# A change to a kernel

A Trainium2 kernel in Tile for eight cores. Each change is traced through the code before it is run; then its result is given, and at the end why.

## The inputs

From the reference program:

~~~python
kernel_name = 'mk_early_fusion_d1_tok_img256_7d6ab7'
~~~

The reference program's inputs, by name, type and shape, before any split over the cores:

~~~text
x: bfloat16 [4, 256, 64, 64]
txt: bfloat16 [4, 512, 256]
L0_tok_bases: bfloat16 [256, 3]
L0_tok_W_spline: bfloat16 [256, 768]
L0_tok_b_spline: bfloat16 [256]
L0_tok_W_base: bfloat16 [256, 256]
L0_tok_b_base: bfloat16 [256]
L0_attn_t: bfloat16 [4]
L0_attn_w_qkv: bfloat16 [256, 384]
L0_attn_mem_kv: bfloat16 [2, 4, 32, 4]
L0_attn_w_out: bfloat16 [128, 256]
L0_attn_b_out: bfloat16 [256]
L0_attn_g_out: bfloat16 [256]
L0_attn_g_pre: bfloat16 [256]
L0_ffn_W_ih: bfloat16 [1024, 256]
L0_ffn_W_hh: bfloat16 [1024, 256]
L0_ffn_b_ih: bfloat16 [1024]
L0_ffn_b_hh: bfloat16 [1024]
L0_ffn_W_lin: bfloat16 [2, 256]
L0_ffn_b_lin: bfloat16 [2]
L0_ffn_fw_att: bfloat16 [1, 256]
L0_ffn_bw_att: bfloat16 [1, 256]
~~~

## The kernel

This version passes the check below.

~~~python
import numpy as np
import concourse.bass as bass
import concourse.tile as tile
from concourse import mybir
from concourse.kernels.custom_comms.mesh import tile_mesh_allgather_device
BF = mybir.dt.bfloat16
F32 = mybir.dt.float32
AF = mybir.ActivationFunctionType
OP = mybir.AluOpType
AX = mybir.AxisListType
GROUPS = [list(range(8))]
NT = 19
NC = 146
L = 16
WARM = 24
XONLY = 8
GATE = (4, 5, 0, 1, 2, 3, 6, 7)
GCOL = ((0, 49), (49, 98), (98, 146))
TT0 = 17.8
TTP = 3.04
BT0 = 47.9
BTP = 0.95
CT0 = 68.5
CTS = (0, 2.2, 3.6, 7.6, 11.6, 15.6, 19.6, 25.2, 30.8, 36.4)
XTS = (11.4, 13.2, 15.4, 17.2, 19.4, 21.2, 23.4, 25.2)
HT0 = 27.4
SLOT = 0.93
def input_shard_spec():
    b = ("core_a", "core_b")
    return {"x": (b, None, None, None), "txt": (b, None, None)}
def kernel(tc, ins, outs):
    nc = tc.nc
    out = outs[0]
    V, S, G, PE, SY = nc.vector, nc.scalar, nc.gpsimd, nc.tensor, nc.sync
    from contextlib import ExitStack
    es = ExitStack()
    cst = es.enter_context(tc.sbuf_pool(name="cst", bufs=1))
    gw = es.enter_context(tc.sbuf_pool(name="gw", bufs=2))
    prc_x = ExitStack()
    prc = prc_x.enter_context(tc.sbuf_pool(name="prc", bufs=1))
    pre = ExitStack()
    prp = pre.enter_context(tc.sbuf_pool(name="prp", bufs=1))
    TMP = {"xr", "vc", "rs1", "wsp", "wba", "wqkv_n", "htx", "hx", "wih_n", "whh_n", "wt", "sg", "sgb", "xnT", "vv", "ek", "sgh",
           "wih_p", "gout", "gout16", "bd", "tba", "tb2", "wr", "ma", "bout", "wout"}
    TMC = {"hb", "hy", "qT", "mcat", "n2", "mv2"}
    TML = {"Hs", "Ss", "op", "ev2", "pay2", "ce", "oneb", "kx", "htt", "car", "tot", "kb", "kT", "c1s"}
    late = []
    def T(shape, dt=BF, name=None):
        pool = late[0] if name in TML else prp if name in TMP else prc if name in TMC or name.startswith("x3_") else cst
        return pool.tile(shape, dt, name=name)
    import ml_dtypes
    ident_np = np.eye(128, dtype=np.float32)
    ident_d = nc.inline_tensor(ident_np.astype(ml_dtypes.bfloat16), name="k_ident")
    mask_np = np.zeros((2, 128, 2), dtype=np.float32)
    mask_np[1, :, 0] = 1.0
    mask_np[0, :, 1] = 1.0
    mask_d = nc.inline_tensor(mask_np, name="k_mask")
    ident = T([128, 128], name="ident")
    bas_b = T([128, 2, 3], name="bas_b")
    wsp = T([128, 2, 768], name="wsp")
    wba = T([128, 2, 256], name="wba")
    S.dma_start(out=bas_b[:], in_=ins["L0_tok_bases"].rearrange("(t p) k -> p t k", p=128))
    S.dma_start(out=ident[:], in_=ident_d[:, :])
    S.dma_start(out=wsp[:], in_=ins["L0_tok_W_spline"].rearrange("(t p) k -> p t k", p=128))
    S.dma_start(out=wba[:], in_=ins["L0_tok_W_base"].rearrange("(t p) k -> p t k", p=128))
    pid = SY.partition_id()
    half = pid % 2
    x = ins["x"][0].rearrange("c h w -> c (h w)").rearrange("(t p) n -> p t n", p=128)
    xr = T([128, 2, 2080], name="xr")
    SY.dma_start(out=xr[:, 0, 32:2080], in_=x[:, 0, bass.ds(half * 2048, 2048)])
    SY.dma_start(out=xr[:, :, 0:32], in_=x[:, :, bass.ds((1 - half) * 2048 + 2016, 32)])
    SY.dma_start(out=xr[:, 1, 32:2080], in_=x[:, 1, bass.ds(half * 2048, 2048)])
    tba = T([128, 2, 256], name="tba")
    G.dma_start(out=tba[:, 0, :], in_=ins["L0_tok_b_spline"][:].partition_broadcast(128))
    G.dma_start(out=tba[:, 1, :], in_=ins["L0_tok_b_base"][:].partition_broadcast(128))
    wqkv_n = T([128, 2, 384], name="wqkv_n")
    G.dma_start(out=wqkv_n[:], in_=ins["L0_attn_w_qkv"].rearrange("(t p) k -> p t k", p=128))
    gpre = T([128, 2], name="gpre")
    G.dma_start(out=gpre[:], in_=ins["L0_attn_g_pre"].rearrange("(t p) -> p t", p=128))
    htx = T([128, 2, 256], name="htx")
    txt = ins["txt"][0]
    SY.dma_start(out=htx[:], in_=txt[bass.ds(half * 256, 256), :].rearrange("(u p) e -> p u e", p=128))
    hx = T([64, 256], name="hx")
    SY.dma_start(out=hx[32:64, :], in_=txt[224:256, :])
    memk = T([128, 4], name="memk")
    SY.dma_start(out=memk[:], in_=ins["L0_attn_mem_kv"][0].rearrange("h d n -> (h d) n"))
    memv = T([128, 4], name="memv")
    SY.dma_start(out=memv[:], in_=ins["L0_attn_mem_kv"][1].rearrange("h d n -> (h d) n"))
    mask = T([128, 2], F32, name="mask")
    SY.dma_start(out=mask[:], in_=mask_d[bass.ds(half, 1), :, :].rearrange("o p k -> (o p) k"))
    wout = T([128, 256], name="wout")
    SY.dma_start(out=wout[:], in_=ins["L0_attn_w_out"][:, :])
    gout = T([128, 256], name="gout")
    SY.dma_start(out=gout[:], in_=ins["L0_attn_g_out"][:].partition_broadcast(128))
    bout = T([128, 256], name="bout")
    SY.dma_start(out=bout[:], in_=ins["L0_attn_b_out"][:].partition_broadcast(128))
    wih_n = T([128, 8, 256], name="wih_n")
    SY.dma_start(out=wih_n[:], in_=ins["L0_ffn_W_ih"].rearrange("(t p) k -> p t k", p=128))
    whh_n = T([128, 8, 256], name="whh_n")
    SY.dma_start(out=whh_n[:], in_=ins["L0_ffn_W_hh"].rearrange("(t p) k -> p t k", p=128))
    bihh = T([128, 2, 8], name="bihh")
    SY.dma_start(out=bihh[:, 0, :], in_=ins["L0_ffn_b_ih"].rearrange("(t p) -> p t", p=128))
    SY.dma_start(out=bihh[:, 1, :], in_=ins["L0_ffn_b_hh"].rearrange("(t p) -> p t", p=128))
    wl = T([128, 2, 2], name="wl")
    for l in range(2):
        SY.dma_start(out=wl[:, l, :], in_=ins["L0_ffn_W_lin"][l].rearrange("(t p) -> p t", p=128))
    bl = T([128, 2], name="bl")
    SY.dma_start(out=bl[:], in_=ins["L0_ffn_b_lin"][:].partition_broadcast(128))
    att = T([128, 2, 2], name="att")
    SY.dma_start(out=att[:, 0, :], in_=ins["L0_ffn_fw_att"][0].rearrange("(t p) -> p t", p=128))
    SY.dma_start(out=att[:, 1, :], in_=ins["L0_ffn_bw_att"][0].rearrange("(t p) -> p t", p=128))
    plan = []
    def at(t, fn, *a):
        plan.append((t, len(plan), fn, a))
    ones = T([128, 128], name="ones")
    V.memset(ones[:], 1.0)
    zero = T([128, 512], name="zero")
    V.memset(zero[:], 0.0)
    onec = T([128, 1], name="onec")
    V.memset(onec[:], 1.0)
    nhalf = T([128, 8], F32, name="nhalf")
    V.memset(nhalf[:], -0.5)
    mv = T([128, NT + 1, 2], F32, name="mv")
    bd = T([128, 3, 128], name="bd")
    V.memset(bd[:], 0.0)
    tb2 = T([128, 256], F32, name="tb2")
    at(17.6, lambda: V.tensor_tensor(tb2[:], tba[:, 0, :], tba[:, 1, :], OP.add))
    bas = T([128, 2, 3], F32, name="bas")
    psx = ExitStack()
    ps = psx.enter_context(tc.psum_pool(name="ps", bufs=1))
    def P(tag, shape, bufs, dt=F32):
        return ps.tile(shape, dt, name=tag, tag=tag, bufs=bufs)
    def keep_warm(n):
        wz = P("cx", [128, 512], 1)
        for i in range(n):
            PE.matmul(wz[:], zero[:, 0:128], zero[:], start=True, stop=True, skip_group_check=True)
    at(10.0, keep_warm, 18)
    at(13.0, lambda: V.tensor_copy(out=bas[:], in_=bas_b[:]))
    wt = T([128, 8, 256], name="wt")
    def prep_wt(q):
        pt = P("pt", [128, 2, 256], 2, BF)
        for i in range(2):
            kk = q * 2 + i
            k, ct = kk // 2, kk % 2
            for et in range(2):
                if k < 3:
                    src = wsp[:, et, ct * 384:(ct + 1) * 384].rearrange("p (c k) -> p k c", k=3)[:, k, :]
                else:
                    src = wba[:, et, ct * 128:(ct + 1) * 128]
                PE.transpose(pt[:, i, et * 128:(et + 1) * 128], src, ident[:])
        V.tensor_copy(out=wt[:, q * 2:(q + 1) * 2, :], in_=pt[:])
    for q in range(4):
        at(16.0 + 0.5 * q, prep_wt, q)
    wr = T([128, 2, 384], name="wr")
    gpre32 = T([128, 2], F32, name="gpre32")
    def prep_wr():
        V.tensor_copy(out=gpre32[:], in_=gpre[:])
        for ct in range(2):
            V.tensor_scalar(wr[:, ct, 0:128], wqkv_n[:, ct, 0:128], gpre32[:, ct:ct + 1], None, OP.mult)
            V.tensor_scalar(wr[:, ct, 128:256], wqkv_n[:, ct, 256:384], gpre32[:, ct:ct + 1], None, OP.mult)
            V.tensor_scalar(wr[:, ct, 256:384], wqkv_n[:, ct, 128:256], gpre32[:, ct:ct + 1], None, OP.mult)
    at(19.0, prep_wr)
    sg = T([128, 8, 16, 130], name="sg")
    xv = xr[:].rearrange("p t (c s) -> p t s c", s=16)
    hsc = T([128, 2, NT + 1], F32, name="hsc")
    hb = T([128, NT, 256], name="hb")
    hy = T([128, NT, 256], name="hy")
    xnT = T([128, 2, NT * 128], name="xnT")
    kmx = T([128, 10], F32, name="kmx")
    qT = T([128, NT * 128], name="qT")
    vv = T([128, 18, 132], name="vv")
    V.memset(vv[:, :, 128:129], 1.0)
    wk = pre.enter_context(tc.sbuf_pool(name="wk", bufs=4))
    hrc = {t: hb[:, t, :] for t in range(16)}
    hrc.update({16: htx[:, 0, :], 17: htx[:, 1, :], 18: hx[:, :]})
    def rows(t):
        return 64 if t == 18 else 128
    def bases(a, b):
        for ct in range(2):
            sgb = wk.tile([128, 2, 130], BF, name="sgb")
            S.activation(sgb[:], xv[:, ct, a:b, :], AF.Sigmoid)
            G.tensor_tensor(sg[:, 6 + ct, a:b, :], sgb[:], xv[:, ct, a:b, :], OP.mult)
            for k in range(3):
                S.activation(sg[:, k * 2 + ct, a:b, :], xv[:, ct, a:b, :], AF.Sigmoid, scale=bas[:, ct, k:k + 1])
    st = {}
    def tok_tile(dst, lhs):
        for kk in range(8):
            PE.matmul(dst, lhs(kk), wt[:, kk, :], start=kk == 0, stop=kk == 7)
    def tok(p):
        hp = P("hp", [128, 2, 256], 2)
        for i in range(2):
            tok_tile(hp[:, i, :], lambda kk: sg[:, kk, 2 * p + i, 2:130])
        st["hp", p] = hp
    def tok_out(p):
        V.tensor_tensor(hb[:, 2 * p:2 * p + 2, :], st.pop(("hp", p))[:], tb2[:].unsqueeze(1).to_broadcast([128, 2, 256]), OP.add)
    sgh = T([128, 8, 32], name="sgh")
    def halo_gather():
        G.tensor_copy(out=sgh[:].rearrange("p k (j s) -> p k s j", j=2), in_=sg[:, :, :, 0:2])
    def halo_tok():
        hp = P("hp", [128, 2, 256], 2)
        tok_tile(hp[0:32, 0, :], lambda kk: sgh[:, kk, :])
        st["hp", "h"] = hp
    def halo_out():
        V.tensor_tensor(hx[0:32, :], st.pop(("hp", "h"))[0:32, 0, :], tb2[0:32, :], OP.add)
    vc = T([128, 20], F32, name="vc")
    rs1 = T([128, 20], F32, name="rs1")
    vc2 = T([128, 20], F32, name="vc2")
    s2 = T([128, 20], F32, name="s2")
    def ln_stats(tiles):
        n, t0, r = len(tiles), tiles[0], rows(tiles[0])
        for t in tiles:
            s6 = wk.tile([128, 6], F32, name="st", bufs=8)
            V.bn_stats(out=s6[:r, :], in_=hrc[t])
            V.bn_aggr(out=mv[:r, t, :], in_=s6[:r, :])
        V.tensor_scalar(vc[:r, t0:t0 + n], mv[:r, t0:t0 + n, 1], 3.90625e-32, None, OP.max)
    def ln_pow(tiles):
        n, t0, r = len(tiles), tiles[0], rows(tiles[0])
        G.tensor_tensor(s2[:r, t0:t0 + n], vc[:r, t0:t0 + n], nhalf[:r, 0:n], OP.pow)
    def ln_apply(tiles):
        n, t0, r = len(tiles), tiles[0], rows(tiles[0])
        xs = []
        for i, t in enumerate(tiles):
            xn = wk.tile([128, 256], BF, name="xn", bufs=4)
            V.tensor_scalar(xn[:r, :], hrc[t], mv[:r, t, 0:1], s2[:r, t:t + 1], OP.subtract, OP.mult)
            xs.append(xn)
        st["xn", t0] = xs
    def rs_a(a, b, r):
        V.tensor_scalar(vc2[:r, a:b], mv[:r, a:b, 1], 1e-5, None, OP.add)
    def rs_b(a, b, r):
        G.tensor_tensor(rs1[:r, a:b], vc2[:r, a:b], nhalf[:r, 0:b - a], OP.pow)
    def rs_c(a, b, r):
        V.tensor_scalar(hsc[:r, 0, a:b], rs1[:r, a:b], 1.0, None, OP.add)
        V.scalar_tensor_tensor(hsc[:r, 1, a:b], mv[:r, a:b, 0], -1.0, rs1[:r, a:b], OP.mult, OP.mult)
    def rs_at(t, a, b, r):
        at(t, rs_a, a, b, r)
        at(t + 0.4, rs_b, a, b, r)
        at(t + 0.9 + 0.4 + 0.16 * (b - a), rs_c, a, b, r)
    def ln_tr(tiles):
        t0, r = tiles[0], rows(tiles[0])
        pt = P("pt", [128, 2, 2, 128], 2, BF)
        for i, xn in enumerate(st.pop(("xn", t0))):
            for ct in range(2):
                PE.transpose(pt[:, ct, i, 0:r], xn[:r, ct * 128:(ct + 1) * 128], ident[:r, :r])
        st["pt", t0] = pt
    def ln_out(tiles, on_act):
        t0, r = tiles[0], rows(tiles[0])
        w = r * len(tiles)
        (S.copy if on_act else V.tensor_copy)(out=xnT[:, :, t0 * 128:t0 * 128 + w],
                                              in_=st.pop(("pt", t0))[:].rearrange("p t i c -> p t (i c)")[:, :, 0:w])
    def kmax_mm(p):
        kp = P("kp", [128, 256], 1)
        for ct in range(2):
            PE.matmul(kp[:], wr[:, ct, 256:384], xnT[:, ct, p * 256:p * 256 + 256], start=ct == 0, stop=ct == 1)
        st["kp", p] = kp
    def kmax(p):
        V.tensor_reduce(out=kmx[:, p:p + 1], in_=st.pop(("kp", p))[:], axis=AX.X, op=OP.max)
    def hy_tile(t):
        r = rows(t)
        if t < 8:
            G.tensor_scalar(hy[:r, t, :], hrc[t], hsc[:r, 0, t:t + 1], hsc[:r, 1, t:t + 1], OP.mult, OP.add)
        else:
            S.activation(hy[:r, t, :], hrc[t], AF.Identity, bias=hsc[:r, 1, t:t + 1], scale=hsc[:r, 0, t:t + 1])
    def ln_at(t0, tiles, on_act, p, lag=0.0):
        at(t0, ln_stats, tiles)
        at(t0 + 1.15, ln_pow, tiles)
        at(t0 + 2.05 + lag * 0.49, ln_apply, tiles)
        at(t0 + 2.8 + lag * 0.5, ln_tr, tiles)
        at(t0 + 3.3 + lag * 0.8, ln_out, tiles, on_act)
        if p is not None:
            at(t0 + 3.8 + lag * 0.9, kmax_mm, p)
            at(t0 + 4.3 + lag * 0.6, kmax, p)
    for p in range(8):
        at(15.0 + 2.9 * p, bases, 2 * p, 2 * p + 2)
        b0 = TT0 + TTP * p
        at(b0, tok, p)
        b0 += 3.0
        at(b0, tok_out, p)
        if p < 7:
            at(b0 + 1.1, ln_stats, [2 * p, 2 * p + 1])
            at(b0 + 2.3, ln_pow, [2 * p, 2 * p + 1])
            at(b0 + TTP + 0.6, ln_apply, [2 * p, 2 * p + 1])
            at(b0 + TTP + 1.4, ln_tr, [2 * p, 2 * p + 1])
            at(b0 + TTP + 2.15, ln_out, [2 * p, 2 * p + 1], p >= 6)
            at(b0 + TTP + 2.6, kmax_mm, p)
            at(b0 + TTP * 2 - 0.02 if p < 6 else b0 + TTP + 3.1, kmax, p)
        else:
            ln_at(b0 + 0.7, [14, 15], True, 7)
    ln_at(17.3, [16, 17], False, 8)
    at(42.0, halo_gather)
    at(44.2, halo_tok)
    at(45.4, halo_out)
    ln_at(46.6, [18], True, None)
    rs_at(24.3, 16, 18, 128)
    rs_at(33.4, 0, 6, 128)
    rs_at(41.6, 6, 12, 128)
    rs_at(46.5, 12, 16, 128)
    rs_at(49.6, 18, 19, 64)
    for i, t in enumerate((16, 17, 8, 9)):
        at((42.1, 42.6, 44.6, 45.1)[i], hy_tile, t)
    for i, t in enumerate((10, 11, 12, 13, 18, 14, 15)):
        at(50.5 + 1.9 * i, hy_tile, t)
    for i in range(8):
        at(59.0 + 1.6 * i, hy_tile, i)
    def q_mm(i, tiles):
        r = rows(tiles[0])
        qv = P(("qq", "qv")[i % 2], [128, 2, 256], 1)
        for j, t in enumerate(tiles):
            for ct in range(2):
                PE.matmul(qv[:r, j, 0:128], xnT[:, ct, t * 128:t * 128 + r], wr[:, ct, 0:128], start=ct == 0, stop=ct == 1)
        st["q", i] = qv
    def q_max(i, tiles):
        n, r = len(tiles), rows(tiles[0])
        qm = wk.tile([128, 8], F32, name="qm")
        qsrc = st["q", i][:r, 0:n, 0:128].rearrange("p i (h d) -> p i h d", d=32)
        V.tensor_reduce(out=qm[:r, 0:4 * n].rearrange("p (i h) -> p i h", h=4), in_=qsrc, axis=AX.X, op=OP.max)
        qs = wk.tile([128, 2, 4, 32], BF, name="qs")
        V.tensor_tensor(qs[:r, 0:n], qsrc,
                        qm[:r, 0:4 * n].rearrange("p (i h) -> p i h", h=4).unsqueeze(3).to_broadcast([r, n, 4, 32]), OP.subtract)
        st["q", i] = qs
    def q_exp(i, tiles):
        n, r = len(tiles), rows(tiles[0])
        eq = wk.tile([128, 2, 4, 32], BF, name="eq")
        S.activation(eq[:r, 0:n], st["q", i][:r, 0:n], AF.Exp)
        st["q", i] = eq
    def q_sum(i, tiles):
        n, r = len(tiles), rows(tiles[0])
        qsum = wk.tile([128, 8], F32, name="qsum")
        V.tensor_reduce(out=qsum[:r, 0:4 * n], in_=st["q", i][:r, 0:n].rearrange("p i h d -> p (i h) d"), axis=AX.X, op=OP.add)
        qrec = wk.tile([128, 8], F32, name="qrec")
        V.reciprocal(qrec[:r, 0:4 * n], qsum[:r, 0:4 * n])
        st["qr", i] = qrec
    def q_norm(i, tiles):
        n, r = len(tiles), rows(tiles[0])
        qn = wk.tile([128, 2, 128], BF, name="qn")
        G.tensor_tensor(qn[:r, 0:n].rearrange("p i (h d) -> p (i h) d", d=32), st["q", i][:r, 0:n].rearrange("p i h d -> p (i h) d"),
                        st.pop(("qr", i))[:r, 0:4 * n].unsqueeze(2).to_broadcast([r, 4 * n, 32]), OP.mult)
        st["q", i] = qn
    def q_tr(i, tiles):
        r = rows(tiles[0])
        qtp = P("pt", [128, 256], 2, BF)
        for j, t in enumerate(tiles):
            PE.transpose(qtp[:, j * 128:j * 128 + r], st["q", i][:r, j, :], ident[:r, :r])
        st["q", i] = qtp
    def q_out(i, tiles):
        t0 = tiles[0]
        w = rows(t0) * len(tiles)
        S.copy(out=qT[:, t0 * 128:t0 * 128 + w], in_=st.pop(("q", i))[:, 0:w])
    for i, tiles in enumerate([[16, 17], [8, 9], [10, 11], [0, 1], [2, 3], [4, 5], [18], [6, 7], [12, 13], [14, 15]]):
        b0 = BT0 + (1.0 + 1.9 * i if i < 5 else 9.7 + 1.25 * (i - 5))
        for dt_, fn in ((0, q_mm), (0.6, q_max), (1.6, q_exp), (2.1, q_sum), (2.8, q_norm), (3.7, q_tr), (4.2, q_out)):
            at(b0 + dt_, fn, i, tiles)
    nm3 = T([128, 2], F32, name="nm3")
    ekm = T([128, 4], name="ekm")
    pr2 = T([128, 3, 34], F32, name="pr2")
    mts = T([4, 2, 128], name="mts")
    gout16 = T([128, 256], F32, name="gout16")
    def mem_a():
        V.tensor_reduce(out=pr2[:, 2, 32:33], in_=memk[:], axis=AX.X, op=OP.max)
        V.tensor_scalar(nm3[:, 0:1], pr2[:, 2, 32:33], -1.0, None, OP.mult)
        V.tensor_scalar(gout16[:], gout[:], 16.0, None, OP.mult)
    def mem_b():
        S.activation(ekm[:], memk[:], AF.Exp, bias=nm3[:, 0:1])
    def mem_c():
        V.tensor_reduce(out=pr2[:, 2, 33:34], in_=ekm[:], axis=AX.X, op=OP.add)
        mt = P("pt", [4, 2, 128], 2, BF)
        PE.transpose(mt[:, 0, :], ekm[:], ident[:])
        PE.transpose(mt[:, 1, :], memv[:], ident[:])
        st["mt"] = mt
    def mem_d():
        V.tensor_copy(out=mts[:], in_=st.pop("mt")[:])
    def mem_e():
        cm = P("kp", [128, 128], 1)
        PE.matmul(cm[:], mts[:, 0, :], mts[:, 1, :], start=True, stop=True)
        st["cm"] = cm
    def mem_f():
        cm = st.pop("cm")
        for h in range(4):
            sl = slice(32 * h, 32 * h + 32)
            V.tensor_copy(out=pr2[sl, 2, 0:32], in_=cm[sl, sl])
    for t, fn in ((46.0, mem_a), (48.6, mem_b), (50.0, mem_c), (51.2, mem_d), (52.5, mem_e), (54.0, mem_f)):
        at(t, fn)
    pay = T([128, 34], F32, name="pay")
    mneg = T([128, 1], name="mneg")
    mdg = T([128, 128], name="mdg")
    mneg32 = T([128, 1], F32, name="mneg32")
    ek = T([128, 18, 128], name="ek")
    ev1 = T([128, 8, 34], F32, name="ev1")
    def warm_b():
        wz = P("cx", [128, 512], 1)
        for i in range(10):
            PE.matmul(wz[:, 0:256], zero[:, 0:128], xnT[:, 1, 12 * 128:14 * 128], start=True, stop=True, skip_group_check=True)
    def k_max():
        V.tensor_reduce(out=mneg[:], in_=kmx[:, 0:9], axis=AX.X, op=OP.max, negate=True)
        V.tensor_copy(out=mneg32[:], in_=mneg[:])
        V.tensor_scalar(mdg[:], ident[:], mneg32[:], None, OP.mult)
        V.tensor_scalar(pay[:, 32:33], mneg[:], -1.0, None, OP.mult)
        st["cx"] = P("cx", [128, 130], 1)
    def kv_mm(p):
        kv = P("hp", [128, 2, 256], 2)
        for i in range(2):
            t = 2 * p + i
            for ct in range(2):
                PE.matmul(kv[:, i, :], xnT[:, ct, t * 128:(t + 1) * 128], wr[:, ct, 128:384],
                          start=i == 0 and ct == 0, stop=False, skip_group_check=True)
            PE.matmul(kv[:, i, 128:256], ones[:], mdg[:], start=False, stop=i == 1, skip_group_check=True)
        st["kv", p] = kv
    def kv_act(p):
        kv = st.pop(("kv", p))
        S.activation(ek[:, 2 * p:2 * p + 2, :], kv[:, :, 128:256], AF.Exp)
        (S.copy if p % 4 == 3 else V.tensor_copy)(out=vv[:, 2 * p:2 * p + 2, 0:128], in_=kv[:, :, 0:128])
    def ctx_mm(p):
        cx = st["cx"]
        for t in (2 * p, 2 * p + 1):
            PE.matmul(cx[:, 0:129], ek[:, t, :], vv[:, t, 0:129], start=t == 0, stop=t == 17)
    def ctx_out():
        cx = st.pop("cx")
        for h in range(4):
            sl = slice(32 * h, 32 * h + 32)
            V.tensor_copy(out=pay[sl, 0:32], in_=cx[sl, sl])
        V.tensor_copy(out=pay[:, 33:34], in_=cx[:, 128:129])
        tile_mesh_allgather_device(tc, ev1[:], pay[:], "R p f -> S p R f", replica_groups=GROUPS)
    at(BT0 - 3.0, warm_b)
    at(BT0, k_max)
    for p in range(9):
        b0 = BT0 + 0.6 + BTP * p
        at(b0, kv_mm, p)
        at(b0 + 1.0, kv_act, p)
        at(b0 + 2.0, ctx_mm, p)
    at(BT0 + 0.6 + BTP * 8 + 2.6, ctx_out)
    bsum = T([128, 8], F32, name="bsum")
    wih_p = T([128, 8, 256], name="wih_p")
    w0c = T([128, 8], F32, name="w0c")
    wihT = T([128, 2, 1024], name="wihT")
    whhT = T([128, 2, 1024], name="whhT")
    wlr = T([128, 2, 128], name="wlr")
    thr = T([128, 1], F32, name="thr")
    att32 = T([128, 2, 2], F32, name="att32")
    fmb = T([128, 2], F32, name="fmb")
    dg = T([128, 3, 2, 128], name="dg")
    nbw = T([128, 2], F32, name="nbw")
    def lw_small():
        V.tensor_tensor(bsum[:], bihh[:, 0, :], bihh[:, 1, :], OP.add)
        V.tensor_copy(out=w0c[:], in_=wih_n[:, :, 0])
        V.tensor_tensor(thr[:], bl[:, 0:1], bl[:, 1:2], OP.subtract)
        V.tensor_copy(out=att32[:], in_=att[:])
        V.tensor_tensor(fmb[:], att32[:, 0, :], att32[:, 1, :], OP.subtract)
        V.tensor_scalar(nbw[:], att32[:, 1, :], -1.0, None, OP.mult)
    def lw_sub(j):
        G.tensor_tensor(wih_p[:, j:j + 2, :], wih_n[:, j:j + 2, :], w0c[:, j:j + 2].unsqueeze(2).to_broadcast([128, 2, 256]), OP.subtract)
    def lw_bias():
        V.tensor_copy(out=wih_p[:, :, 0], in_=bsum[:])
    def lw_tr(i):
        src, dst = ((wih_p, wihT), (whh_n, whhT))[i // 4]
        ct, j = (i // 2) % 2, 4 * (i % 2)
        pt = P("pt", [128, 512], 2, BF)
        for n in range(4):
            PE.transpose(pt[:, n * 128:(n + 1) * 128], src[:, j + n, ct * 128:(ct + 1) * 128], ident[:])
        (S.copy if i % 2 else V.tensor_copy)(out=dst[:, ct, j * 128:(j + 4) * 128], in_=pt[:])
    def lw_dg(ct):
        V.tensor_scalar(dg[:, 0, ct, :], ident[:], 2.0, None, OP.mult)
        V.tensor_scalar(dg[:, 1, ct, :], ident[:], att32[:, 0, ct:ct + 1], None, OP.mult)
        V.tensor_scalar(dg[:, 2, ct, :], ident[:], nbw[:, ct:ct + 1], None, OP.mult)
    def lw_lin(ct):
        G.tensor_tensor(wlr[:, ct, :], wl[:, 1, ct:ct + 1].to_broadcast([128, 128]), wl[:, 0, ct:ct + 1].to_broadcast([128, 128]), OP.subtract)
    at(45.9, lw_small)
    for i in range(4):
        at(48.0 + 1.5 * i, lw_sub, 2 * i)
    at(56.0, lw_bias)
    for ct in range(2):
        at(71.0 + 1.3 * ct, lw_lin, ct)
        at(CT0 + 3.3 + ct, lw_dg, ct)
    for i in range(8):
        at(60.3 + 0.8 * i, lw_tr, i)
    def merge_kv():
        pidv = V.partition_id()
        V.tensor_copy(out=pr2[:, 0:2, :], in_=ev1[:, bass.ds((pidv // 2) * 2, 2), :])
        V.tensor_reduce(out=nm3[:, 1:2], in_=pr2[:, :, 32], axis=AX.X, op=OP.max, negate=True)
        a3 = T([128, 3], F32, name="a3")
        S.activation(a3[:], pr2[:, :, 32], AF.Exp, bias=nm3[:, 1:2])
        t3 = T([128, 3], F32, name="t3")
        V.tensor_tensor(t3[:], a3[:], pr2[:, :, 33], OP.mult)
        ssum = T([128, 2], F32, name="ssum")
        V.tensor_reduce(out=ssum[:, 0:1], in_=t3[:], axis=AX.X, op=OP.add)
        V.reciprocal(ssum[:, 1:2], ssum[:, 0:1])
        coef = T([128, 3], F32, name="coef")
        V.tensor_scalar(coef[:], a3[:], ssum[:, 1:2], 32.0 ** -0.5, OP.mult, OP.mult)
        cm2 = T([128, 32], F32, name="cm2")
        V.tensor_scalar(cm2[:], pr2[:, 2, 0:32], coef[:, 2:3], None, OP.mult)
        V.scalar_tensor_tensor(cm2[:], pr2[:, 1, 0:32], coef[:, 1:2], cm2[:], OP.mult, OP.add)
        for h in range(4):
            sl = slice(32 * h, 32 * h + 32)
            V.scalar_tensor_tensor(bd[sl, 0, sl], pr2[sl, 0, 0:32], coef[sl, 0:1], cm2[sl, :], OP.mult, OP.add)
        bt = P("pt", [128, 128], 2, BF)
        PE.transpose(bt[:], bd[:, 0, :], ident[:])
        V.tensor_copy(out=bd[:, 1, :], in_=bt[:])
        mp = P("hp", [128, 256], 2)
        PE.matmul(mp[:], bd[:, 1, :], wout[:], start=True, stop=True)
        V.scalar_tensor_tensor(mcat[:, 0:256], bout[:], 0.25, mp[:], OP.mult, OP.add)
        V.tensor_tensor(mcat[:, 256:512], mcat[:, 0:256], gout16[:], OP.mult)
    mcat = T([128, 512], name="mcat")
    at(CT0 - 2.0, merge_kv)
    h2 = T([128, NT, 256], name="h2")
    x3T = T([128, 16, 2, 148], name="x3T")
    n2 = T([128, 20], F32, name="n2")
    x3s = [T([128, 256], name=f"x3_{i}") for i in range(6)]
    for i in range(6):
        V.memset(x3s[i][:, 0:1], 1.0)
    mv2 = T([128, NT + 1, 2], F32, name="mv2")
    NG = len(GCOL)
    lpx = ExitStack()
    gp = []
    pools = {}
    def switch():
        psx.close()
        pre.close()
        pools["wc"] = prc_x.enter_context(tc.sbuf_pool(name="wc", bufs=4))
        pools["lp"] = lpx.enter_context(tc.psum_pool(name="lp", bufs=1))
        gp.extend(pools["lp"].tile([128, 512], F32, name=f"gp{g}") for g in range(NG))
    CORD = [[16, 17], [18], [8, 9], [10, 11], [12, 13], [14, 15], [0, 1], [2, 3], [4, 5], [6, 7]]
    seq = [t for tiles in CORD for t in tiles]
    def c_mm(tiles):
        r = rows(tiles[0])
        for t in tiles:
            n = seq.index(t)
            op_ = gp[n] if n < NG else pools["lp"].tile([128, 512], F32, name="co", bufs=3)
            PE.matmul(op_[:r, :], qT[:, t * 128:t * 128 + r], mcat[:], start=True, stop=True)
            st["co", t] = op_
    def c_sq(tiles):
        r = rows(tiles[0])
        for t in tiles:
            jk = pools["wc"].tile([128, 256], BF, name="jk")
            S.activation(jk[:r, :], st["co", t][:r, 0:256], AF.Square, accum_out=n2[:r, t:t + 1])
    def c_max(tiles):
        n, t0, r = len(tiles), tiles[0], rows(tiles[0])
        so = pools["wc"].tile([128, 2, 2], F32, name="so")
        V.tensor_scalar(so[:r, 0, 0:n], n2[:r, t0:t0 + n], 1e-24, None, OP.max)
        st["so", t0] = so
    def c_pow(tiles):
        n, t0, r = len(tiles), tiles[0], rows(tiles[0])
        so = st["so", t0]
        G.tensor_tensor(so[:r, 1, 0:n], so[:r, 0, 0:n], nhalf[:r, 0:n], OP.pow)
    def c_h2(tiles):
        n, t0, r = len(tiles), tiles[0], rows(tiles[0])
        so = st.pop(("so", t0))
        for i, t in enumerate(tiles):
            V.scalar_tensor_tensor(h2[:r, t, :], st.pop(("co", t))[:r, 256:512], so[:r, 1, i:i + 1], hy[:r, t, :], OP.mult, OP.add)
        for i, t in enumerate(tiles):
            s6 = pools["wc"].tile([128, 6], F32, name="st", bufs=8)
            V.bn_stats(out=s6[:r, :], in_=h2[:r, t, :])
            V.bn_aggr(out=mv2[:r, t, :], in_=s6[:r, :])
        rs = pools["wc"].tile([128, 2, 2], F32, name="rs")
        V.tensor_scalar(rs[:r, 0, 0:n], mv2[:r, t0:t0 + n, 1], 1e-5, None, OP.add)
        st["rs", t0] = rs
    def c_pow2(tiles):
        n, t0, r = len(tiles), tiles[0], rows(tiles[0])
        rs = st["rs", t0]
        G.tensor_tensor(rs[:r, 1, 0:n], rs[:r, 0, 0:n], nhalf[:r, 0:n], OP.pow)
    def c_x3(tiles):
        t0, r = tiles[0], rows(tiles[0])
        rs = st.pop(("rs", t0))
        for i, t in reversed(list(enumerate(tiles))):
            x3 = x3s[seq.index(t) % 6]
            (G if i else V).tensor_scalar(x3[:r, 1:256], h2[:r, t, 1:256], mv2[:r, t, 0:1], rs[:r, 1, i:i + 1], OP.subtract, OP.mult)
    def c_tr(tiles):
        t0, r = tiles[0], rows(tiles[0])
        pt = pools["lp"].tile([128, 2, 2, 128], BF, name="ct", bufs=2)
        for i, t in enumerate(tiles):
            x3 = x3s[seq.index(t) % 6]
            for ct in range(2):
                PE.transpose(pt[:, i, ct, 0:r], x3[:r, ct * 128:(ct + 1) * 128], ident[:r, :r])
        st["ct", t0] = pt
    def c_out(tiles):
        t0 = tiles[0]
        pt = st.pop(("ct", t0))
        if t0 < 16:
            S.copy(out=x3T[:, t0:t0 + 2, :, 2:130], in_=pt[:])
        elif t0 == 16:
            for u in range(2):
                for ct in range(2):
                    (S.copy if ct else V.tensor_copy)(out=x3T[:, :, ct, 132 + 8 * u:140 + 8 * u],
                                                      in_=pt[:, u, ct, :].rearrange("p (c s) -> p s c", s=16))
        else:
            for ct in range(2):
                im = pt[:, 0, ct, 0:32].rearrange("p (j s) -> p s j", j=2)
                tx = pt[:, 0, ct, 32:64].rearrange("p (j s) -> p s j", j=2)
                V.tensor_copy(out=x3T[:, :, ct, 0:2], in_=im)
                hsel = pools["wc"].tile([128, 16, 2], F32, name="hsel")
                V.tensor_scalar(hsel[:], im, mask[:, 1:2], None, OP.mult)
                V.scalar_tensor_tensor(x3T[:, :, ct, 130:132], tx, mask[:, 0:1], hsel[:], OP.mult, OP.add)
    at(CT0 - 0.01, switch)
    for t, tiles in zip(CTS, CORD):
        for dt_, fn in ((0, c_mm), (0.4, c_sq), (1.3, c_max), (1.5, c_pow), (2.4, c_h2), (4.4, c_pow2), (5.2, c_x3), (6.6, c_tr), (7.1, c_out)):
            at(CT0 + t + dt_, fn, tiles)
    h0s = T([128, 2, NC], name="h0s")
    c0s = T([128, 2, NC], name="c0s")
    steps = [(2, s) for s in range(8, 16)] + [(1, s) for s in range(16)] + [(0, s) for s in range(16)]
    steps = steps[len(steps) - WARM - 16:]
    hprev = [None] * NG
    X = [None] * NG
    def new_x(g):
        a, b = GCOL[g]
        return gw.tile([128, 2, 2, b - a], BF, name=f"X{g}", bufs=3)
    for g in range(NG):
        X[g] = new_x(g)
        V.memset(X[g][:, 1], 0.0)
    def xpart(k, g):
        d, s = steps[k]
        a, b = GCOL[g]
        w = b - a
        for n, j in enumerate(GATE[:6] if k < XONLY - 1 else GATE):
            for ct in range(2):
                PE.matmul(gp[g][:, n * w:(n + 1) * w], wihT[:, ct, j * 128:(j + 1) * 128], x3T[:, s, ct, 2 - d + a:2 - d + b],
                          start=(n == 0 and ct == 0), stop=(k < XONLY and ct == 1), skip_group_check=True)
    def hpart(k, g):
        a, b = GCOL[g]
        w = b - a
        for n, j in enumerate(GATE):
            for ct in range(2):
                PE.matmul(gp[g][:, n * w:(n + 1) * w], whhT[:, ct, j * 128:(j + 1) * 128], hprev[g][:, ct, :],
                          start=False, stop=ct == 1, skip_group_check=True)
    def gates(k, g):
        a, b = GCOL[g]
        w = b - a
        S.activation(X[g][:, 0].rearrange("p t c -> p (t c)"), gp[g][:, 0:2 * w], AF.Tanh)
        sgt = gw.tile([128, 3, 2, w], BF, name=f"sgt{g}")
        ng = 2 if k < XONLY - 1 else 3
        S.activation(sgt[:, 0:ng].rearrange("p j t c -> p (j t c)"), gp[g][:, 2 * w:(2 + 2 * ng) * w], AF.Sigmoid)
        return sgt
    def product(k, g, sgt):
        a, b = GCOL[g]
        tt_ = gw.tile([128, 2, 2, b - a], BF, name=f"tt{g}")
        V.tensor_tensor(tt_[:], sgt[:, 0:2], X[g][:], OP.mult)
        return tt_
    def state(k, g, tt_):
        a, b = GCOL[g]
        X[g] = new_x(g)
        V.tensor_tensor(X[g][:, 1], tt_[:, 0], tt_[:, 1], OP.add)
    def hidden(k, g, sgt):
        d, s = steps[k]
        a, b = GCOL[g]
        th = gw.tile([128, 2, b - a], BF, name=f"th{g}")
        S.activation(th[:], X[g][:, 1], AF.Tanh)
        if k >= WARM:
            hn = Hs[:, s, :, a:b]
        elif k == WARM - 1:
            hn = h0s[:, :, a:b]
        else:
            hn = gw.tile([128, 2, b - a], BF, name=f"h{g}")[:]
        V.tensor_tensor(hn, sgt[:, 2], th[:], OP.mult)
        if k == WARM - 1:
            if g == 0:
                V.tensor_scalar(h0s[:, :, 0:1], h0s[:, :, 0:1], mask[:, 0:1], None, OP.mult)
                V.tensor_scalar(X[g][:, 1, :, 0:1], X[g][:, 1, :, 0:1], mask[:, 0:1], None, OP.mult)
            G.tensor_copy(out=c0s[:, :, a:b], in_=X[g][:, 1])
        if k == WARM + 15:
            G.tensor_copy(out=c1s[:, :, a:b], in_=X[g][:, 1])
        hprev[g] = hn
    def cell(k, g):
        sgt = gates(k, g)
        tt_ = product(k, g, sgt)
        state(k, g, tt_)
        if k >= XONLY - 1:
            hidden(k, g, sgt)
    late_h = [None]
    def slot(k, g):
        xpart(k, g)
        hpart(k, g)
        sgt = gates(k, g)
        tt_ = product(k, g, sgt)
        if late_h[0] is not None:
            hidden(*late_h[0])
        state(k, g, tt_)
        late_h[0] = (k, g, sgt)
    def flush():
        hidden(*late_h[0])
        late_h[0] = None
    def account(s):
        dl = lp.tile([128, NC], F32, name="ct", bufs=2)
        for ct in range(2):
            PE.matmul(dl[:], wlr[:, ct, :], Hs[:, s, ct, :], start=ct == 0, stop=ct == 1)
        w = gw.tile([128, 2, NC], BF, name="w")
        V.scalar_tensor_tensor(w[:], dl[:].unsqueeze(1).to_broadcast([128, 2, NC]), thr[:, 0:1], Hs[:, s], OP.is_gt, OP.mult)
        G.tensor_tensor(Ss[:, s + 1], Ss[:, s], w[:], OP.add)
    def partial(t, a, extra=None):
        ob = lp.tile([128, 256], F32, name="co", bufs=3)
        for ct in range(2):
            dst = ob[:, ct * 128:(ct + 1) * 128]
            for i in range(3):
                PE.matmul(dst, a[ct][i], dg[:, i, ct, :], start=ct == 0 and i == 0, stop=False, skip_group_check=True)
            if extra is not None:
                PE.matmul(dst, extra[ct], ident[:], start=False, stop=False, skip_group_check=True)
        V.tensor_tensor(op[:, t, :], ob[:], h2[:, t, :], OP.add)
    def img_partial(t):
        partial(t, [[Hs[:, t, ct, 0:128], Ss[:, t, ct, 0:128], Ss[:, t + 1, ct, 0:128]] for ct in range(2)])
    K = len(steps)
    sv = {}
    for k in range(WARM):
        for g in range(NG):
            if k < XONLY:
                b0 = CT0 + XTS[k] + 0.45 * g
            else:
                b0 = CT0 + HT0 + SLOT * (3 * (k - XONLY) + g)
            at(b0 - 0.4, xpart, k, g)
            if k >= XONLY:
                at(b0, hpart, k, g)
            at(b0 + 0.66, lambda k, g: sv.__setitem__((k, g), gates(k, g)), k, g)
            at(b0 + 1.2, lambda k, g: sv.__setitem__((k, g, 1), product(k, g, sv[k, g])), k, g)
            at(b0 + 1.5, lambda k, g: state(k, g, sv.pop((k, g, 1))), k, g)
            if k >= XONLY - 1:
                at(b0 + 1.76, lambda k, g: hidden(k, g, sv.pop((k, g))), k, g)
    MAN = {mybir.EngineType.PE, mybir.EngineType.Activation, mybir.EngineType.DVE}
    with tc.manual_schedule(engines=MAN | {mybir.EngineType.Pool}):
        for t, n, fn, a in sorted(plan, key=lambda e: e[:2]):
            fn(*a)
    lp = pools["lp"]
    prc_x.close()
    evp = es.enter_context(tc.sbuf_pool(name="evp", bufs=1))
    late.append(evp)
    evo = evp.tile([128, 8, 18 * 256], BF, name="evo")
    Hs = T([128, 16, 2, NC], name="Hs")
    Ss = T([128, 17, 2, NC], name="Ss")
    G.memset(Ss[:, 0], 0.0)
    c1s = T([128, 2, NC], name="c1s")
    op = T([128, 18, 256], name="op")
    ev2 = T([128, 8, 260], F32, name="ev2")
    pay2 = T([128, 260], F32, name="pay2")
    cc_x = ExitStack()
    cc = cc_x.enter_context(tc.collective(replica_groups=GROUPS, shared_outs=[evo[:], ev2[:]], sems=6))
    incs = {}
    def send(q, dst, src):
        incs[q] = (cc.remote_dma_broadcast_einops(dst, src, remote_sem=cc.sems[q], repeat="R p f -> S p R f"), dst)
    def send_tiles(q, a, b):
        send(q, evo[:, :, a * 256:b * 256], op[:, a:b, :].rearrange("p t e -> p (t e)"))
    with tc.manual_schedule(engines=MAN):
        for k in range(WARM, K):
            s = steps[k][1]
            for g in range(NG):
                slot(k, g)
                if g == 1 and s > 0:
                    account(s - 1)
                if g == 2 and s > 1:
                    img_partial(s - 2)
            if s % 4 == 1 and s > 4:
                send_tiles(s // 4 - 1, s - 5, s - 1)
        flush()
    account(15)
    img_partial(14)
    ce = T([128, 2, 2, 129], F32, name="ce")
    V.memset(ce[:, :, :, 0:1], 0.0)
    oneb = T([128, 128], name="oneb")
    V.memset(oneb[:], 1.0)
    for ct in range(2):
        V.tensor_tensor_scan(ce[:, ct, 0, 1:129], oneb[:], Ss[:, 16, ct, 0:128], 0.0, OP.mult, OP.add)
        V.tensor_tensor_scan(ce[:, ct, 1, 1:17], oneb[:, 0:16], Ss[:, 16, ct, 130:146], 0.0, OP.mult, OP.add)
        V.tensor_scalar(pay2[:, ct * 128:(ct + 1) * 128], ce[:, ct, 0, 0:128], fmb[:, ct:ct + 1], None, OP.mult)
    V.tensor_copy(out=pay2[:, 256:258], in_=ce[:, :, 0, 128])
    V.tensor_copy(out=pay2[:, 258:260], in_=ce[:, :, 1, 16])
    send(5, ev2[:], pay2[:])
    img_partial(15)
    send_tiles(3, 12, 16)
    kx = T([128, 2, 16, 16], name="kx")
    htt = T([128, 3, 2, 256], name="htt")
    for ct in range(2):
        V.tensor_scalar(kx[:, ct], ce[:, ct, 1, 0:16].unsqueeze(2).to_broadcast([128, 16, 16]), fmb[:, ct:ct + 1], None, OP.mult)
        for i, src in enumerate((Hs[:, :, ct, 130:146], Ss[:, 0:16, ct, 130:146], Ss[:, 1:17, ct, 130:146])):
            S.copy(out=htt[:, i, ct, :].rearrange("p (c s) -> p c s", s=16), in_=src.rearrange("p s c -> p c s"))
    for u in range(2):
        partial(16 + u, [[htt[:, i, ct, 128 * u:128 * u + 128] for i in range(3)] for ct in range(2)],
                [kx[:, ct, u * 8:u * 8 + 8, :].rearrange("p c s -> p (c s)") for ct in range(2)])
    send_tiles(4, 16, 18)
    for q in (5, 0, 1, 2, 3, 4):
        cc.wait_inc(cc.sems[q], incs[q][0], acquire=[incs[q][1]])
    cc_x.close()
    lpx.close()
    po = es.enter_context(tc.psum_pool(name="po", bufs=4))
    tt = ev2[:, :, 256:260].rearrange("p (b h) (g t) -> p b h g t", h=2, g=2)
    car = T([128, 4, 2, 2, 2], F32, name="car")
    tot = T([128, 4, 2], F32, name="tot")
    V.memset(car[:, :, 0, 0, :], 0.0)
    V.tensor_copy(out=car[:, :, 1, 0, :], in_=tt[:, :, 0, 0, :])
    V.tensor_tensor(car[:, :, 0, 1, :], tt[:, :, 0, 0, :], tt[:, :, 1, 0, :], OP.add)
    V.tensor_tensor(car[:, :, 1, 1, :], car[:, :, 0, 1, :], tt[:, :, 0, 1, :], OP.add)
    V.tensor_tensor(tot[:], car[:, :, 1, 1, :], tt[:, :, 1, 1, :], OP.add)
    V.tensor_tensor(tot[:], tot[:], att32[:, 1, :].unsqueeze(1).to_broadcast([128, 4, 2]), OP.mult)
    carf = car[:].rearrange("p b h g t -> p (b h g) t")
    V.tensor_tensor(carf, carf, fmb[:].unsqueeze(1).to_broadcast([128, 16, 2]), OP.mult)
    carb = car[:].rearrange("p b h g t -> p b (h g) t")
    V.tensor_tensor(carb, carb, tot[:].unsqueeze(2).to_broadcast([128, 4, 4, 2]), OP.add)
    ksr = car[:].rearrange("p b h g t -> p (b h) g t")
    kb = T([128, 8, 2, 2, 128], name="kb")
    kT = T([128, 8, 512], name="kT")
    for r in range(8):
        V.tensor_tensor(kb[:, r, 0], ev2[:, r, 0:256].rearrange("p (t c) -> p t c", t=2),
                        ksr[:, r, 0, :].unsqueeze(2).to_broadcast([128, 2, 128]), OP.add)
        V.tensor_copy(out=kb[:, r, 1], in_=ksr[:, r, 1, :].unsqueeze(2).to_broadcast([128, 2, 128]))
        kp2 = po.tile([128, 512], F32, name="kp2")
        for i in range(4):
            PE.matmul(kp2[:, i * 128:(i + 1) * 128], kb[:, r, i // 2, i % 2, :], ident[:], start=True, stop=True)
        S.copy(out=kT[:, r, :], in_=kp2[:])
        b, hf = r // 2, r % 2
        iv = evo[:, r, 0:4096].rearrange("p (s e) -> p s e", s=16)
        tv = evo[:, r, 4096:4608].rearrange("p (u e) -> p u e", u=2)
        E = G if r in (5, 7) else V
        E.tensor_tensor(iv, iv, kT[:, r, 0:256].unsqueeze(1).to_broadcast([128, 16, 256]), OP.add)
        E.tensor_tensor(tv, tv, kT[:, r, 256:512].unsqueeze(1).to_broadcast([128, 2, 256]), OP.add)
        SY.dma_start(out=out[b, hf * 2048:(hf + 1) * 2048, :].rearrange("(c s) e -> c (s e)", s=16), in_=evo[:, r, 0:4096])
        S.dma_start(out=out[b, 4096 + hf * 256:4096 + (hf + 1) * 256, :].rearrange("(u p) e -> p u e", p=128), in_=tv)
    es.close()
~~~

## The check

Each version is built for the chip and then run in the instruction-level simulator with its race detector on. The run must end, and the outputs must be finite and agree with the reference within bounds. A version can fail by a data race, a semaphore race, a deadlock, NaN or inf, wrong values, a read of memory that it has not written, or a refusal by the build. The simulator fills memory that was never written with NaN and refuses most reads of bytes that still belong to an earlier tile. Tile gives a tile its slot at its first write; tiles of one tag take their slots in the order in which the code first writes them, while other ready work may be reordered; a deadlock over slots is found when the kernel is built.

## Change 1, to the kernel above

~~~diff
--- before.py
+++ after.py
@@ -179,9 +179,11 @@
         for ct in range(2):
             sgb = wk.tile([128, 2, 130], BF, name="sgb")
             S.activation(sgb[:], xv[:, ct, a:b, :], AF.Sigmoid)
-            G.tensor_tensor(sg[:, 6 + ct, a:b, :], sgb[:], xv[:, ct, a:b, :], OP.mult)
+            st["sgb", a, ct] = sgb
             for k in range(3):
                 S.activation(sg[:, k * 2 + ct, a:b, :], xv[:, ct, a:b, :], AF.Sigmoid, scale=bas[:, ct, k:k + 1])
+    def silu(a, b, ct):
+        G.tensor_tensor(sg[:, 6 + ct, a:b, :], st.pop(("sgb", a, ct))[:], xv[:, ct, a:b, :], OP.mult)
     st = {}
     def tok_tile(dst, lhs):
         for kk in range(8):
@@ -208,9 +210,10 @@
     s2 = T([128, 20], F32, name="s2")
     def ln_stats(tiles):
         n, t0, r = len(tiles), tiles[0], rows(tiles[0])
-        for t in tiles:
-            s6 = wk.tile([128, 6], F32, name="st", bufs=8)
+        ss = [wk.tile([128, 6], F32, name="st", bufs=8) for t in tiles]
+        for t, s6 in zip(tiles, ss):
             V.bn_stats(out=s6[:r, :], in_=hrc[t])
+        for t, s6 in zip(tiles, ss):
             V.bn_aggr(out=mv[:r, t, :], in_=s6[:r, :])
         V.tensor_scalar(vc[:r, t0:t0 + n], mv[:r, t0:t0 + n, 1], 3.90625e-32, None, OP.max)
     def ln_pow(tiles):
@@ -271,8 +274,10 @@
             at(t0 + 4.3 + lag * 0.6, kmax, p)
     for p in range(8):
         at(15.0 + 2.9 * p, bases, 2 * p, 2 * p + 2)
+        for ct in range(2):
+            at(17.4 + TTP * p + 1.52 * ct, silu, 2 * p, 2 * p + 2, ct)
         b0 = TT0 + TTP * p
-        at(b0, tok, p)
+        at(b0 + 1.3, tok, p)
         b0 += 3.0
         at(b0, tok_out, p)
         if p < 7:
@@ -282,7 +287,7 @@
             at(b0 + TTP + 1.4, ln_tr, [2 * p, 2 * p + 1])
             at(b0 + TTP + 2.15, ln_out, [2 * p, 2 * p + 1], p >= 6)
             at(b0 + TTP + 2.6, kmax_mm, p)
-            at(b0 + TTP * 2 - 0.02 if p < 6 else b0 + TTP + 3.1, kmax, p)
+            at(b0 + TTP * 2 + 0.55 if p < 6 else b0 + TTP + 3.1, kmax, p)
         else:
             ln_at(b0 + 0.7, [14, 15], True, 7)
     ln_at(17.3, [16, 17], False, 8)
@@ -387,8 +392,8 @@
     ev1 = T([128, 8, 34], F32, name="ev1")
     def warm_b():
         wz = P("cx", [128, 512], 1)
-        for i in range(10):
-            PE.matmul(wz[:, 0:256], zero[:, 0:128], xnT[:, 1, 12 * 128:14 * 128], start=True, stop=True, skip_group_check=True)
+        for i in range(6):
+            PE.matmul(wz[:], zero[:, 0:128], zero[:], start=True, stop=True, skip_group_check=True)
     def k_max():
         V.tensor_reduce(out=mneg[:], in_=kmx[:, 0:9], axis=AX.X, op=OP.max, negate=True)
         V.tensor_copy(out=mneg32[:], in_=mneg[:])
@@ -419,7 +424,7 @@
             V.tensor_copy(out=pay[sl, 0:32], in_=cx[sl, sl])
         V.tensor_copy(out=pay[:, 33:34], in_=cx[:, 128:129])
         tile_mesh_allgather_device(tc, ev1[:], pay[:], "R p f -> S p R f", replica_groups=GROUPS)
-    at(BT0 - 3.0, warm_b)
+    at(44.7, warm_b)
     at(BT0, k_max)
     for p in range(9):
         b0 = BT0 + 0.6 + BTP * p
@@ -544,9 +549,10 @@
         so = st.pop(("so", t0))
         for i, t in enumerate(tiles):
             V.scalar_tensor_tensor(h2[:r, t, :], st.pop(("co", t))[:r, 256:512], so[:r, 1, i:i + 1], hy[:r, t, :], OP.mult, OP.add)
-        for i, t in enumerate(tiles):
-            s6 = pools["wc"].tile([128, 6], F32, name="st", bufs=8)
+        ss = [pools["wc"].tile([128, 6], F32, name="st", bufs=8) for t in tiles]
+        for t, s6 in zip(tiles, ss):
             V.bn_stats(out=s6[:r, :], in_=h2[:r, t, :])
+        for t, s6 in zip(tiles, ss):
             V.bn_aggr(out=mv2[:r, t, :], in_=s6[:r, :])
         rs = pools["wc"].tile([128, 2, 2], F32, name="rs")
         V.tensor_scalar(rs[:r, 0, 0:n], mv2[:r, t0:t0 + n, 1], 1e-5, None, OP.add)
~~~

### Trace

1. Hunks in order.
 - `bases`: the Pool multiply leaves; the `sgb` tile (pool `wk`, 4 slots) goes into `st["sgb", a, ct]`. A new `silu` does the multiply into `sg[:, 6 + ct, a:b, :]`.
 - `ln_stats`: both `s6` tiles (tag `st`, 8 slots) are taken first; both `bn_stats` then precede both `bn_aggr`.
 - Plan: `silu` at 17.4 + 3.04p + 1.52ct; `tok` 1.3 later (PSUM tag `hp`, 2 slots).
 - `kmax` for p < 6 moves 0.57 later (PSUM tag `kp`, 1 slot).
 - `warm_b`: six matmuls of `zero` by `zero` into all 512 columns of `wz` (tag `cx`, 1 slot), instead of ten reading `xnT`; its time goes from 44.9 to 44.7.
 - `c_h2`: the same regrouping of `bn_stats` and `bn_aggr`, in pool `wc`.

2. The plan decides the code order. `sorted(plan, key=lambda e: e[:2])` calls each entry by time, under `manual_schedule` for PE, Activation, DVE and Pool. A consumer must therefore be called after its producer, and a slot is safe if a tile's last accessor is called before a later tile of the same tag takes it. If both hold throughout, the waits all point backward in one common sequence and cannot form a cycle.

3. Does `silu` find its key and its data? `bases(p)` is at 15.0 + 2.9p, `silu(p, 0)` at 17.4 + 3.04p.
 - p=0: 15.0, then 17.4 and 18.92.
 - p=3: 23.7, then 26.52 and 28.04.
 - p=7: 35.3, then 38.68 and 40.2.
 The key uses `a = 2p` and `ct` on both sides, so each pop removes the matching tile. `st = {}` stands textually after both functions, but it runs before the plan is executed, and the closures look it up then. The Activation write of `sgb[:]` covers the whole tile [128, 2, 130] before Pool reads it. The lookup is sound.

4. Can four `sgb` slots run out, now that tiles live longer? Each `bases` takes two, so `bases(p+2)` reuses the slots of `bases(p)`. It runs at 20.8 + 2.9p, and `silu(p, 1)` at 18.92 + 3.04p. For p=0: 18.92 before 20.8. For p=3: 28.04 before 29.5. For p=5, the last reuse: 34.12 before 35.3. The gap shrinks to 1.18 but stays positive, so every reader of the old tile has been traced when its slot is taken. Activation may wait there for Pool, but that Pool multiply, and the Pool work ahead of it, depends only on work called earlier.

5. Is the row `sg[:, 6 + ct]` complete before its readers? `tok(p)` reads all eight `kk` at 19.1 + 3.04p; `silu(p, 1)` is at 18.92 + 3.04p, 0.18 earlier. p=0 gives 18.92 and 19.1; p=7 gives 40.2 and 40.38. `halo_gather` reads columns 0:2 of all rows at 42.0, after 40.2. No unwritten `sg` byte is read. Operands are three SBUF views of equal shape [128, 2, 130], with no PSUM on Pool, which the Trainium skill's PSUM page would forbid.

6. Does the later `tok` overtake its evacuation or the `hp` rotation? `tok_out(p)` stays at 20.8 + 3.04p, 1.7 after `tok(p)`, so `st.pop(("hp", p))` finds its key. With two slots, `tok(p+2)` at 25.18 + 3.04p follows `tok_out(p)`. At the end: `tok(7)` 40.38, `tok_out(7)` 42.08, `halo_tok` 44.2, `halo_out` 45.4, `kv_mm(0)` 48.5. `wt` is complete by 17.5 and `tb2` by 17.6. The rotation holds.

7. `kmax` and its single `kp` slot. `kmax_mm(p)` is at 26.44 + 3.04p, `kmax(p)` now at 27.43 + 3.04p, `kmax_mm(p+1)` at 29.48 + 3.04p. p=0: 26.44, 27.43, 29.48. p=3: 35.56, 36.55, 38.60. p=5: 41.64, 42.63, then `kmax_mm(6)` at 44.68. `kmax(6)` is at 45.18, `kmax_mm(7)` at 46.58, `kmax(7)` at 47.08; pair 8 runs at 21.1 and 21.6. `k_max` reads `kmx[:, 0:9]` at 47.9, when all nine columns have writers. `mem_e` takes `kp` at 52.5. Could the DVE queue jam because `kmax(p)` now sits behind `tok_out(p+2)` at 26.88 + 3.04p? That waits for `tok(p+2)` at 25.18 + 3.04p, which PE issues before `kmax_mm(p)`; nothing in that chain needs `kmax(p)`. No cycle.

8. `warm_b`. `zero` is [128, 512] bf16, memset before the plan. The output is 512 fp32 columns, one 2 KiB bank, the limit the Trainium skill's PSUM page gives. Tag `cx` has one slot: `keep_warm` at 10.0, `warm_b` at 44.7, and the `k_max` tile, first written by `ctx_mm(0)` at 50.5. Does residue reach the context sum? `start=t == 0` clears the bank's bits and overwrites columns 0:129; `ctx_out` reads only columns up to 128. Zero times zero leaves zeros in any case. The dropped `xnT` read carried no needed order: `kv_mm` and `q_mm` read `xnT` themselves, after its `ln_out` calls.

9. `ln_stats`. For [0, 1] the first writes come in list order into two distinct `s6` tiles; `zip(tiles, ss)` gives each `bn_aggr` its own statistics and column `mv[:r, t, :]`. For [18], r is 64 and one tile is used. Two live tiles fit eight slots; a later call's tiles follow all earlier readers. The Trainium skill's VectorE page warns that a same-engine read after write is not safe by itself; here Tile tracks the `s6` write and read and places the wait. `vc` is still computed after both aggregates.

10. `c_h2`. Both `h2` rows are written before either `bn_stats`, as before. `mv2` columns t0 to t0+n are filled before `rs` reads them. `[18]` gives a single tile. Tag `st` in `wc` has its own eight slots, and the pool is opened by `switch` at 68.49, before the first `c_h2` at 70.9. Values are unchanged.

11. The new kernel-level `for ct` loop binds a name; `silu` receives `ct` as an argument, so no late binding occurs. The `silu` inputs `xr` and `sgb` live in pools closed at 68.49, long after 40.2.

12. Weighing: every moved call keeps its producer before it and its slot release before reuse, and the arithmetic is the same. The riskiest new access is the `sgb` read by `silu`, kept longer across four slots; it closes because `17.4 + TTP * p + 1.52 * ct` falls before `bases` of p+2 and before `at(b0 + 1.3, tok, p)` for all p. A pass is expected.

Verdict before the run: it passes the check (chance of passing: 95 in 100).

### Result

The version passed the check.

## Why change 1 passed

A near version read memory that it had not written, or went out of bounds:

~~~text
concourse.bass_interp.WorkerFailure: Worker process crashed during simulation: 1 (exit code 1), 2 (exit code 1), 3 (exit code 1), 4 (exit code 1), 5 (exit code 1), 6 (exit code 1), 7 (exit code 1), 8 (exit code 1)
Worker 1 raised RuntimeError: Attempt to read data for sbuf tensor sg_177 (id: 39) accessed memory that's uninitialized
(The other workers' errors are in this exception's `raised`, and on stderr.)
~~~

From that version to this one:

~~~diff
--- before.py
+++ after.py
@@ -278,5 +278,5 @@
             at(17.4 + TTP * p + 1.52 * ct, silu, 2 * p, 2 * p + 2, ct)
         b0 = TT0 + TTP * p
-        at(b0, tok, p)
+        at(b0 + 1.3, tok, p)
         b0 += 3.0
         at(b0, tok_out, p)
~~~

The place most likely to break is the order of `silu` and `tok`. Under `manual_schedule` the code order is the plan's time order. After the change, row `sg[:, 6 + ct]` is written by `silu`, called at 17.4 + 3.04p and 18.92 + 3.04p. `tok` reads all eight `kk` rows of `sg`, so it must come later. `at(b0 + 1.3, tok, p)` puts it at 19.1 + 3.04p, 0.18 after the second `silu`.

The near version has `at(b0, tok, p)`, which is 17.8 + 3.04p. There `silu(p, 0)` precedes `tok(p)`, but `silu(p, 1)` comes 1.12 after it. Row `kk = 7` is therefore read before any write is traced, so no dependency can make the matmul wait for it. The message names the tensor, `sg_177`, and uninitialized memory. It does not name the instruction; the row 7 matmul of `tok(0)` is the likely reader.

The rule comes from the code and the message: a reader called before its writer has no write to wait for. In the kernel before the change, `bases` itself issued the Pool multiply. `bases(p)` is called at 15.0 + 2.9p, before `tok(p)` at 17.8 + 3.04p, and that protected the same read.

On a chip. No chip run of this version is shown, and a pass in the simulator leaves that open.

The trace in hindsight. Step 5 decided it: `silu(p, 1)` at 18.92 + 3.04p against `tok(p)` at 19.1 + 3.04p, with a margin of 0.18 for every p. The near version removes exactly the 1.3 that makes this margin. Step 4's slot margins recount correctly: 1.88 for p=0, 1.46 for p=3 and 1.18 for p=5. Step 7's times and step 6's evacuation order also hold. The pass settles the doubts about the `sgb` slots, the single `kp` slot and the regrouped `bn_stats` in the simulator.

To carry over. When a write is split out of a producer into its own entry of a time-sorted plan, compute the time of its last part against every reader's time for the first and last trips.
